# A change to a kernel

A Trainium2 kernel in Tile for eight cores. Each change is traced through the code before it is run; then its result is given, and at the end why.

## The inputs

From the reference program:

~~~python
kernel_name = 'mk_adaln_d1_jaxref_r8_443441'
~~~

The reference program's inputs, by name, type and shape, before any split over the cores:

~~~text
L0_attn_hidden_states: bfloat16 [8, 512, 128]
L0_attn_Wq: bfloat16 [128, 1024]
L0_attn_Wk: bfloat16 [128, 1024]
L0_attn_Wv: bfloat16 [128, 1024]
L0_attn_Wo: bfloat16 [1024, 128]
L0_attn_rel_bias: bfloat16 [32, 16]
L0_ffn_Wg: bfloat16 [8, 128]
L0_ffn_W1: bfloat16 [8, 352, 128]
L0_ffn_W2: bfloat16 [8, 352, 128]
L0_ffn_W3: bfloat16 [8, 128, 352]
L0_c: bfloat16 [8, 128]
L0_wmod: bfloat16 [128, 768]
~~~

## The kernel

This version passes the check below. Lines that stand in the diff are not repeated here, as marked.

~~~python
import numpy as np
from concourse import mybir
import concourse.bass as bass
F = mybir.dt.float32
FR = mybir.dt.float32r
BF = mybir.dt.bfloat16
U32 = mybir.dt.uint32
A = mybir.AluOpType
AF = mybir.ActivationFunctionType
AX = mybir.AxisListType
S, D, H, DK, E, HID = 512, 128, 16, 64, 8, 352
NB, MAXD = 32, 128
SHIFT = 20.0
NEARW = 308
GL = 435
def input_shard_spec():
    ax = ("core_a", "core_b", "hbm")
    return {"L0_attn_hidden_states": (ax, None, None), "L0_c": (ax, None)}
def _bucket(rp):
    rp = np.asarray(rp)
    nb = NB // 2
    ret = (rp > 0).astype(np.int32) * nb
    a = np.abs(rp)
    me = nb // 2
    f = np.maximum(a, 1).astype(np.float32)
    large = me + (np.log(f / np.float32(me)) / np.float32(np.log(MAXD / me)) * np.float32(nb - me)).astype(np.int32)
    large = np.minimum(large, nb - 1)
    return ret + np.where(a < me, a, large)
def _consts():
    n = np.arange(GL)
    oh = np.zeros((NB, GL), np.float32)
    oh[_bucket(217 - n), n] += 1.0
    oh[15] -= 1.0
    dl = np.zeros((NB, 128), np.float32)
    dl[31] += 1.0
    dl[15] -= 1.0
    rel = np.concatenate([oh, dl], 1)
    sel = np.zeros((E, E, 128), np.float32)
    for e in range(E):
        sel[e, e] = 1.0
    return rel, sel.reshape(E, E * 128), np.eye(128, dtype=np.float32)
def low_cols(j):
    return max(0, 128 * j - 90)
def near_end(j):
    return min(S, 128 * j + 218)
def kernel(tc, ins, outs):
    nc = tc.nc
    rel_np, sel_np, eye_np = _consts()
    rel_d = nc.inline_tensor(rel_np, name="c_rel")
    sel_d = nc.inline_tensor(sel_np, name="c_sel")
    eye_d = nc.inline_tensor(eye_np, name="c_eye")
    gscr = nc.dram_tensor("g_scratch", [H, GL], F)
    x_in, c_in = ins["L0_attn_hidden_states"], ins["L0_c"]
    PE, ACT, DVE, POOL = (
        mybir.EngineType.PE,
        mybir.EngineType.Activation,
        mybir.EngineType.DVE,
        mybir.EngineType.Pool,
# ... lines 59 to 70 stand in the diff
        nc.sync.dma_start(eye[:], eye_d[:, :])
        wmod_b = sb.tile([128, 768], BF, name="wmod_b")
        nc.scalar.dma_start(wmod_b[:], ins["L0_wmod"][:, :])
        wq = sb.tile([128, 1024], BF, name="wq")
        nc.sync.dma_start(wq[:], ins["L0_attn_Wq"][:, :])
        wkk = sb.tile([128, 1024], BF, name="wkk")
        nc.sync.dma_start(wkk[:], ins["L0_attn_Wk"][:, :])
        wv = sb.tile([128, 1024], BF, name="wv")
        nc.sync.dma_start(wv[:], ins["L0_attn_Wv"][:, :])
        relc = sb.tile([NB, GL + 128], F, name="relc")
        nc.gpsimd.dma_start(relc[:], rel_d[:, :])
        rb_b = sb.tile([NB, H], BF, name="rb_b")
        nc.gpsimd.dma_start(rb_b[:], ins["L0_attn_rel_bias"][:, :])
        shiftc = sb.tile([128, 1], F, name="shiftc")
# ... lines 85 to 94 stand in the diff
        ot = sb.tile([128, 8, S], FR, name="ot")
        x2 = sb.tile([128, 4, 128], F, name="x2")
        def layernorm(src, tag):
            st = wk.tile([128, 4, 6], F, name="st")
            mv = wk.tile([128, 4, 2], F, name="mv")
            for c in range(4):
                nc.vector.bn_stats(st[:, c, :], src[:, c, :])
                nc.vector.bn_aggr(mv[:, c, :], st[:, c, :])
            rs = wk.tile([128, 4], F, name="rs")
            nc.scalar.activation(rs[:], mv[:, :, 1], AF.Ln, bias=epsc[:, 0:1])
            rstd = wk.tile([128, 4], F, name="rstd")
            nc.scalar.activation(rstd[:], rs[:], AF.Exp, scale=-0.5)
            xh = wk.tile([128, 4, 128], F, name="xh")
            for c in range(4):
                nc.vector.tensor_scalar(xh[:, c, :], src[:, c, :], mv[:, c, 0:1], rstd[:, c : c + 1], op0=A.subtract, op1=A.mult)
            return xh
        xh = layernorm(x_b, "1")
        cf = wk.tile([128, 1], F, name="cf")
        nc.vector.tensor_copy(cf[:], c_b[:])
        e1 = wk.tile([128, 1], F, name="e1")
        ab = wk.tile([128, 1], F, name="ab")
        nc.vector.scalar_tensor_tensor(ab[:], cf[:], -1.0, cf[:], op0=A.mult, op1=A.max)
        nc.scalar.activation(e1[:], ab[:], AF.Exp, scale=-1.0)
        num = wk.tile([128, 1], F, name="num")
        ge = wk.tile([128, 1], F, name="ge")
        nc.vector.tensor_scalar(ge[:], cf[:], 0.0, None, op0=A.is_ge)
        om = wk.tile([128, 1], F, name="om")
        nc.vector.tensor_scalar(om[:], e1[:], -1.0, 1.0, op0=A.mult, op1=A.add)
        nc.vector.scalar_tensor_tensor(num[:], om[:], ge[:, 0:1], e1[:], op0=A.mult, op1=A.add)
        den = wk.tile([128, 1], F, name="den")
        nc.vector.tensor_scalar(den[:], e1[:], 1.0, None, op0=A.add)
        rden = wk.tile([128, 1], F, name="rden")
        nc.vector.reciprocal(rden[:], den[:])
        sc_ = wk.tile([128, 1], F, name="sc_")
# ... lines 129 to 150 stand in the diff
        )
        hh = sb.tile([128, S], BF, name="hh")
        hl = sb.tile([128, S], BF, name="hl")
        hhr = sb.tile([128, S], BF, name="hhr")
        hlr = sb.tile([128, S], BF, name="hlr")
# ... lines 156 to 165 stand in the diff
        nc.sync.dma_start(gscr[:, :], gsb[:])
# ... lines 167 to 174 stand in the diff
        gn_ = wk.tile([128, 2, 128], F, name="gn_")
        nc.vector.tensor_scalar(gn_[:], gpv, -1.0, 0.25, op0=A.mult, op1=A.max)
        ga_ = wk.tile([128, 2, 128], F, name="ga_")
        nc.vector.tensor_tensor(ga_[:], gn_[:], gpv, op=A.max)
        nc.vector.scalar_tensor_tensor(gB[:], sg2[:], -1.0, ga_[:], op0=A.add, op1=A.mult)
        def load_eb(i):
            t = ebp.tile([128, 2, NEARW], F, name="eb")
# ... lines 182 to 443 stand in the diff
~~~

## The check

Each version is built for the chip and then run in the instruction-level simulator with its race detector on. The run must end, and the outputs must be finite and agree with the reference within bounds. A version can fail by a data race, a semaphore race, a deadlock, NaN or inf, wrong values, a read of memory that it has not written, or a refusal by the build. The simulator fills memory that was never written with NaN and refuses most reads of bytes that still belong to an earlier tile. Tile gives a tile its slot at its first write; tiles of one tag take their slots in the order in which the code first writes them, while other ready work may be reordered; a deadlock over slots is found when the kernel is built.

## Change 1, to the kernel above

~~~diff
--- before.py
+++ after.py
@@ -59,12 +59,12 @@
     )
     with tc.sbuf_pool(name="sb", bufs=1) as sb, tc.sbuf_pool(name="wk", bufs=1) as wk, tc.sbuf_pool(
         name="nz", bufs=2
-    ) as nz, tc.sbuf_pool(name="fw", bufs=3) as fw, tc.psum_pool(
+    ) as nz, tc.sbuf_pool(name="fw", bufs=5) as fw, tc.psum_pool(
         name="ps", bufs=1
-    ) as ps, tc.sbuf_pool(name="ebp", bufs=3) as ebp, tc.sbuf_pool(name="pp", bufs=6) as pp:
+    ) as ps, tc.sbuf_pool(name="ebp", bufs=4) as ebp, tc.sbuf_pool(name="pp", bufs=9) as pp:
         nc.scalar.preload_act_table_set("natural_log_exp_and_others")
         x_b = sb.tile([128, 4, 128], BF, name="x_b")
-        nc.sync.dma_start(x_b[:], x_in[0].rearrange("(p c) d -> p c d", c=4))
+        nc.sync.dma_start(x_b[:].rearrange("p (h c) d -> p h c d", h=2), x_in[0].rearrange("(h p c) d -> p h c d", h=2, c=2))
         c_b = sb.tile([128, 1], BF, name="c_b")
         nc.scalar.dma_start(c_b[:], c_in[0:1, :].rearrange("o d -> d o"))
         eye = sb.tile([128, 128], F, name="eye")
@@ -85,10 +85,12 @@
         nc.vector.memset(shiftc[:], -SHIFT)
         epsc = sb.tile([128, 1], F, name="epsc")
         nc.vector.memset(epsc[:], 1e-5)
+        nhalf = sb.tile([128, 2], F, name="nhalf")
+        nc.vector.memset(nhalf[:], -0.5)
         vt = sb.tile([128, 4, 8, 3, 64], FR, name="vt")
         nc.gpsimd.memset(vt[:, :, :, 1, :].bitcast(F), 1.0)
-        iot = sb.tile([128, 4, E], F, name="iot")
-        nc.gpsimd.iota(iot[:], pattern=[[0, 4], [1, E]], base=0, channel_multiplier=0, allow_small_or_imprecise_dtypes=True)
+        iot = sb.tile([128, 2, E], F, name="iot")
+        nc.gpsimd.iota(iot[:], pattern=[[0, 2], [1, E]], base=0, channel_multiplier=0, allow_small_or_imprecise_dtypes=True)
         modv = sb.tile([128, 4], F, name="modv")
         gB = sb.tile([128, 2, 128], F, name="gB")
         clow = sb.tile([128, H], F, name="clow")
@@ -129,22 +131,29 @@
         nc.vector.tensor_mul(sc_[:], num[:], rden[:])
         sc = wk.tile([128, 1], F, name="sc")
         nc.vector.tensor_mul(sc[:], sc_[:], cf[:])
-        scB = wk.tile([128, 128], F, name="scB")
-        nc.vector.tensor_copy(scB[:], sc[:, 0:1].to_broadcast([128, 128]))
-        wmod = sb.tile([128, 768], F, name="wmod")
-        nc.gpsimd.tensor_copy(wmod[:], wmod_b[:])
+        scp = wk.tile([128, 3], BF, name="scp")
+        nc.vector.tensor_copy(scp[:, 0:1], sc[:])
+        scr1 = wk.tile([128, 1], F, name="scr1")
+        nc.vector.tensor_tensor(scr1[:], sc[:], scp[:, 0:1], op=A.subtract)
+        nc.vector.tensor_copy(scp[:, 1:2], scr1[:])
+        scr2 = wk.tile([128, 1], F, name="scr2")
+        nc.vector.tensor_tensor(scr2[:], scr1[:], scp[:, 1:2], op=A.subtract)
+        nc.vector.tensor_copy(scp[:, 2:3], scr2[:])
         mp = ps.tile([128, 512], F, name="mp", tag="m")
         for n, i in enumerate((0, 1, 3, 4)):
-            nc.tensor.matmul(mp[:, n : n + 1], wmod[:, i * 128 : (i + 1) * 128], sc[:], start=True, stop=True)
+            for k in range(3):
+                nc.tensor.matmul(
+                    mp[:, n : n + 1], wmod_b[:, i * 128 : (i + 1) * 128], scp[:, k : k + 1], start=(k == 0), stop=(k == 2)
+                )
         nc.vector.tensor_copy(modv[:], mp[:, 0:4])
         nc.vector.tensor_scalar(modv[:, 1:4:2], modv[:, 1:4:2], 1.0, None, op0=A.add)
-        hT = ps.tile([128, S], F, name="hT", tag="ao")
+        hT = ps.tile([128, S], F, name="hT", tag="g", bufs=3)
         for c in range(4):
             nc.tensor.transpose(hT[:, c * 128 : (c + 1) * 128], xh[:, c, :], eye[:])
         h32 = wk.tile([128, S], F, name="h32")
         nc.scalar.activation(
-            h32[:].rearrange("d (p c) -> d c p", c=4),
-            hT[:].rearrange("d (c p) -> d c p", c=4),
+            h32[:].rearrange("d (h p c) -> d h c p", h=2, c=2),
+            hT[:].rearrange("d (h c p) -> d h c p", h=2, c=2),
             AF.Identity,
             bias=modv[:, 0:1],
             scale=modv[:, 1:2],
@@ -156,10 +165,10 @@
         nc.vector.tensor_copy(hh[:], h32[:])
         nc.vector.tensor_tensor(hl[:], h32[:], hh[:], op=A.subtract)
         nc.scalar.copy(hhr[:], hh[:, ::-1])
-        nc.gpsimd.tensor_copy(hlr[:], hl[:, ::-1])
+        nc.vector.tensor_copy(hlr[:], hl[:, ::-1])
         rb = wk.tile([NB, H], F, name="rb")
         nc.gpsimd.tensor_copy(rb[:], rb_b[:])
-        gps = ps.tile([H, GL], F, name="gps", tag="ao")
+        gps = ps.tile([H, GL], F, name="gps", tag="g", bufs=3)
         nc.tensor.matmul(gps[:], rb[:], relc[:, 0:GL], start=True, stop=True)
         gsb = wk.tile([H, GL], F, name="gsb")
         nc.scalar.activation(gsb[:], gps[:], AF.Exp)
@@ -167,8 +176,18 @@
         mp2 = ps.tile([128, 512], F, name="mp2", tag="m")
         nc.tensor.matmul(mp2[:, 256:272], relc[:, GL : GL + 128], rb[:], start=True, stop=True)
         nc.vector.tensor_scalar(clow[:], mp2[:, 256:272], -SHIFT, None, op0=A.add)
+        scB = wk.tile([128, 3, 128], BF, name="scB")
+        for k in range(3):
+            nc.vector.tensor_copy(scB[:, k, :], scp[:, k : k + 1].to_broadcast([128, 128]))
         for n, i in enumerate((2, 5)):
-            nc.tensor.matmul(mp2[:, n * 128 : n * 128 + 128], scB[:], wmod[:, i * 128 : (i + 1) * 128], start=True, stop=True)
+            for k in range(3):
+                nc.tensor.matmul(
+                    mp2[:, n * 128 : n * 128 + 128],
+                    scB[:, k, :],
+                    wmod_b[:, i * 128 : (i + 1) * 128],
+                    start=(k == 0),
+                    stop=(k == 2),
+                )
         gpv = mp2[:, 0:256].rearrange("p (n d) -> p n d", n=2)
         sg2 = wk.tile([128, 2, 128], F, name="sg2")
         nc.vector.tensor_scalar(sg2[:], gpv, 0.0, 2.0, op0=A.is_ge, op1=A.mult)
@@ -182,262 +201,333 @@
             g0 = gscr[2 * i : 2 * i + 2, :]
             nc.sync.dma_start(t[:], bass.AP(tensor=g0.tensor, offset=g0.offset, ap=[[1, 128], [GL, 2], [1, NEARW]]))
             return t
-        ebs = {0: load_eb(0), 1: load_eb(1)}
+        ebs = {(0, 0): load_eb(0), (0, 1): load_eb(1)}
         wo_b = sb.tile([128, 8, 128], BF, name="wo_b")
         nc.sync.dma_start(wo_b[:], ins["L0_attn_Wo"].rearrange("(c p) d -> p c d", p=128))
         selr_f = sb.tile([E, E, 128], F, name="selr_f")
         nc.sync.dma_start(selr_f[:], sel_d.rearrange("a (b c) -> a b c", b=E))
         wg_b = sb.tile([E, 128], BF, name="wg_b")
         nc.sync.dma_start(wg_b[:], ins["L0_ffn_Wg"][:, :])
-        w3b = sb.tile([128, E, HID], BF, name="w3b")
-        nc.sync.dma_start(w3b[:], ins["L0_ffn_W3"].rearrange("e d h -> d e h"))
+        w3t = sb.tile([128, 3, E, 128], BF, name="w3t")
         w1t = sb.tile([128, E * HID], BF, name="w1t")
         w2t = sb.tile([128, E * HID], BF, name="w2t")
         nc.sync.dma_start_transpose(w1t[:], ins["L0_ffn_W1"].rearrange("e h d -> (e h) d"))
         nc.sync.dma_start_transpose(w2t[:], ins["L0_ffn_W2"].rearrange("e h d -> (e h) d"))
+        for u, h0 in enumerate((0, 128, 256)):
+            hs = min(128, HID - h0)
+            nc.sync.dma_start_transpose(
+                w3t[0:hs, u, :, :].rearrange("h e d -> h (e d)"),
+                ins["L0_ffn_W3"].rearrange("e d h -> (e d) h")[:, h0 : h0 + hs],
+            )
         wo_r = sb.tile([128, 8, 128], FR, name="wo_r")
         nc.gpsimd.tensor_copy(wo_r[:], wo_b[:])
         selr = sb.tile([E, E, 128], BF, name="selr")
-        eyeb = sb.tile([128, 128], BF, name="eyeb")
-        nc.gpsimd.tensor_copy(eyeb[:], eye[:])
+        wgf = wk.tile([E, 128], F, name="wgf")
+        nc.gpsimd.tensor_copy(wgf[:], wg_b[:])
         nc.gpsimd.tensor_copy(selr[:], selr_f[:])
         qk_hi = sb.tile([128, 8, 2, S], BF, name="qk_hi")
         qk_lo = sb.tile([128, 8, 2, S], BF, name="qk_lo")
-        tags = ["sp", "sp", "pv"]
-        nproj = [0]
-        def ptile():
-            t = tags[nproj[0] % 3]
-            nproj[0] += 1
-            return ps.tile([128, 2, S], F, name="prj", tag=t, bufs=2 if t == "sp" else 1)
-        with tc.manual_schedule(engines={PE}):
-            def proj_qk(i):
-                pj = ptile()
-                for m, (w, hs_) in enumerate(((wq, (hh, hl)), (wkk, (hhr, hlr)))):
-                    for n in range(2):
-                        nc.tensor.matmul(pj[:, m, :], w[:, i * 128 : (i + 1) * 128], hs_[n][:], start=(n == 0), stop=(n == 1))
-                nc.scalar.copy(qk_hi[:, i, :, :], pj[:])
-                nc.vector.tensor_tensor(qk_lo[:, i, :, :], pj[:], qk_hi[:, i, :, :], op=A.subtract)
-            def proj_v(j):
-                pj = ptile()
-                rev = slice((3 - j) * 128, (4 - j) * 128)
-                for half in range(2):
-                    for n, src in enumerate((hhr, hlr)):
-                        nc.tensor.matmul(
-                            pj[:, half, :], src[:, rev], wv[:, half * 512 : (half + 1) * 512], start=(n == 0), stop=(n == 1)
-                        )
-                src = pj[:].rearrange("p a (h u d) -> p (a h) u d", u=2, d=64)
-                if j % 2:
-                    nc.vector.tensor_copy(vt[:, j, :, 0:3:2, :], src)
-                else:
-                    nc.scalar.copy(vt[:, j, :, 0:3:2, :], src)
-            proj_qk(0)
-            for j in range(4):
-                proj_v(j)
-            for i in range(1, 8):
-                proj_qk(i)
-        Ps = {}
-        pvt = {}
-        ozt = {}
-        def scores(i, j):
-            sp = ps.tile([128, 2, S], F, name="sp", tag="sp", bufs=2)
-            hi, lo = qk_hi, qk_lo
-            for n, (kk, qq) in enumerate(((hi, hi), (lo, hi), (hi, lo))):
+        NQ = S // 2
+        def gtile(shape, name, dt=F):
+            return ps.tile(shape, dt, name=name, tag="g", bufs=3)
+        def proj_qk(i):
+            for m, (w, hs_) in enumerate(((wq, (hh, hl)), (wkk, (hhr, hlr)))):
+                pj = gtile([128, S], "prj")
+                for n in range(2):
+                    nc.tensor.matmul(pj[:], w[:, i * 128 : (i + 1) * 128], hs_[n][:], start=(n == 0), stop=(n == 1))
+                nc.scalar.copy(qk_hi[:, i, m, :], pj[:])
+                nc.vector.tensor_tensor(qk_lo[:, i, m, :], pj[:], qk_hi[:, i, m, :], op=A.subtract)
+        def proj_v(j, half):
+            pj = gtile([128, S], "prv")
+            rev = slice((3 - j) * 128, (4 - j) * 128)
+            for n, src in enumerate((hhr, hlr)):
+                nc.tensor.matmul(pj[:], src[:, rev], wv[:, half * 512 : (half + 1) * 512], start=(n == 0), stop=(n == 1))
+            srcv = pj[:].rearrange("p (h u d) -> p h u d", u=2, d=64)
+            dst = vt[:, j, half * 4 : half * 4 + 4, 0:3:2, :]
+            if j % 2:
+                nc.vector.tensor_copy(dst, srcv)
+            else:
+                nc.scalar.copy(dst, srcv)
+        Ps, pvt, ozt = {}, {}, {}
+        JORD = {0: (1, 0, 2, 3), 1: (1, 3, 2, 0)}
+        def scores(s, j):
+            h, i = s
+            q0 = h * NQ
+            sp = ps.tile([128, 2, NQ], F, name="sp", tag="sp", bufs=4)
+            for n, (kk, qq) in enumerate(((qk_hi, qk_hi), (qk_lo, qk_hi), (qk_hi, qk_lo))):
                 for a in range(2):
                     r = slice(a * 64, a * 64 + 64)
                     nc.tensor.matmul(
                         sp[:, a, :],
                         kk[r, i, 1, (3 - j) * 128 : (4 - j) * 128],
-                        qq[r, i, 0, :],
-                        start=(n == 0),
+                        qq[r, i, 0, q0 : q0 + NQ],
+                        start=(n == 0 and a == 0),
                         stop=(n == 2),
+                        skip_group_check=True,
                     )
-            P = pp.tile([128, 2, S], FR, name="P")
-            lc, ne = low_cols(j), near_end(j)
-            if lc:
-                for a in range(2):
+            P = pp.tile([128, 2, NQ], FR, name="P")
+            lc = min(max(low_cols(j) - q0, 0), NQ)
+            ne = min(max(near_end(j) - q0, 0), NQ)
+            for a in range(2):
+                if lc:
                     nc.scalar.activation(
                         P[:, a, 0:lc], sp[:, a, 0:lc], AF.Exp, bias=clow[:, 2 * i + a : 2 * i + a + 1], scale=0.25
                     )
-            nc.scalar.activation(P[:, :, lc:S], sp[:, :, lc:S], AF.Exp, bias=shiftc[:, 0:1], scale=0.25)
-            m0 = lc - 128 * j + 90
-            eng = nc.vector if j in (0, 3) else nc.gpsimd
-            eng.tensor_tensor(
-                P[:, :, lc:ne], P[:, :, lc:ne].bitcast(F), ebs[i][:, :, m0 : m0 + ne - lc], op=A.mult
-            )
-            Ps[i, j] = P
-        def pv(i, j):
-            if j == 0:
-                pvt[i] = ps.tile([128, 2, S], F, name="pv", tag="pv", bufs=1)
-            P = Ps.pop((i, j))
+            if lc < NQ:
+                nc.scalar.activation(P[:, :, lc:NQ], sp[:, :, lc:NQ], AF.Exp, bias=shiftc[:, 0:1], scale=0.25)
+            if ne > lc:
+                m0 = q0 + lc - 128 * j + 90
+                eng = nc.vector if (h, j) in ((0, 0), (1, 3)) else nc.gpsimd
+                eng.tensor_tensor(
+                    P[:, :, lc:ne], P[:, :, lc:ne].bitcast(F), ebs[s][:, :, m0 : m0 + ne - lc], op=A.mult
+                )
+            Ps[s, j] = P
+        def pv(s):
+            h, i = s
+            t = ps.tile([128, 2, NQ], F, name="pv", tag="m")
+            for n, j in enumerate(JORD[h]):
+                P = Ps.pop((s, j))
+                for a in range(2):
+                    nc.tensor.matmul(
+                        t[:, a, :],
+                        vt[:, j, i, a : a + 2, :].rearrange("p u d -> p (u d)"),
+                        P[:, a, :],
+                        start=(n == 0 and a == 0),
+                        stop=(n == 3),
+                        skip_group_check=True,
+                    )
+            pvt[s] = t
+        def evac(s):
+            t = pvt.pop(s)
+            oz = nz.tile([128, NQ], F, name="oz")
+            lnz = nz.tile([128, NQ], F, name="lnz")
             for a in range(2):
-                nc.tensor.matmul(pvt[i][:, a, :], vt[:, j, i, a : a + 2, :].rearrange("p u d -> p (u d)"), P[:, a, :], start=(j == 0), stop=(j == 3))
-            if j == 3:
-                oz = nz.tile([128, S], F, name="oz")
-                lnz = nz.tile([128, S], F, name="lnz")
-                for a in range(2):
-                    o, z = a * 64, 64 - a * 64
-                    nc.scalar.activation(lnz[o : o + 64, :], pvt[i][z : z + 64, a, :], AF.Ln)
-                    nc.vector.tensor_copy(oz[o : o + 64, :], pvt[i][o : o + 64, a, :])
-                ozt[i] = (oz, lnz)
-        def norm(i):
-            oz, rz = ozt.pop(i)
+                o, z = a * 64, 64 - a * 64
+                nc.scalar.activation(lnz[o : o + 64, :], t[z : z + 64, a, :], AF.Ln)
+                nc.vector.tensor_copy(oz[o : o + 64, :], t[o : o + 64, a, :])
+            ozt[s] = (oz, lnz)
+        def norm(s):
+            h, i = s
+            oz, rz = ozt.pop(s)
             nc.scalar.activation(rz[:], rz[:], AF.Exp, scale=-1.0)
             nc.vector.tensor_tensor(
-                ot[:, i, :].rearrange("k (c p) -> k p c", c=4),
-                oz[:].rearrange("k (p c) -> k p c", c=4),
-                rz[:].rearrange("k (p c) -> k p c", c=4),
+                ot[:, i, h * NQ : (h + 1) * NQ].rearrange("k (c p) -> k p c", c=2),
+                oz[:].rearrange("k (p c) -> k p c", c=2),
+                rz[:].rearrange("k (p c) -> k p c", c=2),
                 op=A.mult,
             )
-        ao = ps.tile([128, 4, 128], F, name="ao", tag="ao")
-        def wo_mm(i):
-            for c in range(4):
+        aos = {}
+        def wo_mm(h):
+            ao = gtile([128, 2, 128], "ao")
+            for i in range(8):
+                for c in range(2):
+                    nc.tensor.matmul(
+                        ao[:, c, :],
+                        ot[:, i, h * NQ + c * 128 : h * NQ + (c + 1) * 128],
+                        wo_r[:, i, :],
+                        start=(i == 0 and c == 0),
+                        stop=(i == 7),
+                        skip_group_check=True,
+                    )
+            aos[h] = ao
+        h2f = sb.tile([128, S], F, name="h2f")
+        h2b = sb.tile([128, S], BF, name="h2b")
+        wT = sb.tile([E, S], BF, name="wT")
+        wgT = wk.tile([128, E], F, name="wgT")
+        def wg_prep():
+            t = gtile([128, E], "wgp")
+            nc.tensor.transpose(t[:], wgf[:], eye[0:E, 0:E])
+            nc.vector.tensor_copy(wgT[:], t[:])
+        xh2s, h2ps, scss, wts = {}, {}, {}, {}
+        def ln2_a(h):
+            ao = aos.pop(h)
+            cs = slice(2 * h, 2 * h + 2)
+            tmp = nz.tile([128, 2, 128], F, name="tmp")
+            nc.vector.tensor_tensor(tmp[:], ao[:], gB[:, 0:1, :].to_broadcast([128, 2, 128]), op=A.mult)
+            nc.vector.tensor_tensor(x2[:, cs, :], tmp[:], x_b[:, cs, :], op=A.add)
+            st = nz.tile([128, 2, 6], F, name="st2")
+            mv = nz.tile([128, 2, 2], F, name="mv2")
+            for c in range(2):
+                nc.vector.bn_stats(st[:, c, :], x2[:, 2 * h + c, :])
+                nc.vector.bn_aggr(mv[:, c, :], st[:, c, :])
+            rs = nz.tile([128, 2], F, name="rs2")
+            nc.vector.tensor_scalar(rs[:], mv[:, :, 1], 1e-5, None, op0=A.add)
+            rstd = nz.tile([128, 2], F, name="rstd2")
+            nc.gpsimd.tensor_tensor(rstd[:], rs[:], nhalf[:], op=A.pow)
+            xh2 = nz.tile([128, 2, 128], F, name="xh2")
+            for c in range(2):
+                nc.vector.tensor_scalar(
+                    xh2[:, c, :], x2[:, 2 * h + c, :], mv[:, c, 0:1], rstd[:, c : c + 1], op0=A.subtract, op1=A.mult
+                )
+            xh2s[h] = xh2
+        def ln2_b(h):
+            xh2 = xh2s.pop(h)
+            t = gtile([128, NQ], "hT2")
+            for c in range(2):
+                nc.tensor.transpose(t[:, c * 128 : (c + 1) * 128], xh2[:, c, :], eye[:])
+            hs_ = slice(h * NQ, (h + 1) * NQ)
+            nc.vector.tensor_scalar(h2f[:, hs_], t[:], modv[:, 3:4], modv[:, 2:3], op0=A.mult, op1=A.add)
+            nc.vector.tensor_copy(h2b[:, hs_], h2f[:, hs_])
+        def router_a(h):
+            t = gtile([128, 2, E], "scp2")
+            for c in range(2):
                 nc.tensor.matmul(
-                    ao[:, c, :],
-                    ot[:, i, c * 128 : (c + 1) * 128],
-                    wo_r[:, i, :],
-                    start=(i == 0 and c == 0),
-                    stop=(i == 7),
-                    skip_group_check=True,
-                )
-        w3t = sb.tile([128, 24, 128], BF, name="w3t")
-        chunks = [(e, h0, min(128, HID - h0)) for e in range(E) for h0 in (0, 128, 256)]
-        def w3_group(g):
-            tp = ps.tile([128, 8, 128], BF, name="tp", tag="m")
-            for u in range(8):
-                e, h0, hs = chunks[g * 8 + u]
-                nc.tensor.transpose(tp[0:hs, u, :], w3b[:, e, h0 : h0 + hs], eyeb[:])
-            for u in range(8):
-                e, h0, hs = chunks[g * 8 + u]
-                nc.vector.tensor_copy(w3t[0:hs, g * 8 + u, :], tp[0:hs, u, :])
-        LAG = 2
-        with tc.manual_schedule(engines={PE, ACT, DVE}):
-            batches = [(i, h) for i in range(8) for h in range(2)]
-            for b in range(16 + LAG):
-                if b < 16:
-                    i, h = batches[b]
-                    if h == 0 and i + 2 < 8:
-                        ebs[i + 2] = load_eb(i + 2)
-                    scores(i, 2 * h)
-                    scores(i, 2 * h + 1)
-                if b >= LAG:
-                    i, h = batches[b - LAG]
-                    pv(i, 2 * h)
-                    pv(i, 2 * h + 1)
-                    if h == 0 and i >= 1:
-                        norm(i - 1)
-                    if h == 1 and i >= 1:
-                        wo_mm(i - 1)
-                    if h == 1 and i in (3, 4, 5):
-                        w3_group(i - 3)
-            norm(7)
-            wo_mm(7)
-        dums = wk.tile([128, 1], F, name="dums")
-        nc.scalar.activation(dums[:], epsc[:], AF.Silu)
-        tmp = wk.tile([128, 4, 128], F, name="tmp", tag="tt")
-        nc.vector.tensor_tensor(tmp[:], ao[:], gB[:, 0:1, :].to_broadcast([128, 4, 128]), op=A.mult)
-        nc.vector.tensor_tensor(x2[:], tmp[:], x_b[:], op=A.add)
-        xh2 = layernorm(x2, "2")
-        hT2 = ps.tile([128, S], F, name="hT2", tag="m")
-        for c in range(4):
-            nc.tensor.transpose(hT2[:, c * 128 : (c + 1) * 128], xh2[:, c, :], eye[:])
-        h2f = sb.tile([128, S], F, name="h2f")
-        nc.scalar.activation(h2f[:], hT2[:], AF.Identity, bias=modv[:, 2:3], scale=modv[:, 3:4])
-        h2b = sb.tile([128, S], BF, name="h2b")
-        nc.vector.tensor_copy(h2b[:], h2f[:])
-        rt = ps.tile([128, 512], F, name="rt", tag="ao")
-        wgf = wk.tile([E, 128], F, name="wgf")
-        nc.gpsimd.tensor_copy(wgf[:], wg_b[:])
-        nc.tensor.transpose(rt[:, 64 : 64 + E], wgf[:], eye[0:E, 0:E])
-        wgT = wk.tile([128, E], F, name="wgT")
-        nc.vector.tensor_copy(wgT[:], rt[:, 64 : 64 + E])
-        scp = rt[:, 0:32].rearrange("p (c e) -> p c e", c=4)
-        for c in range(4):
-            nc.tensor.matmul(scp[:, c, :], h2f[:, c * 128 : (c + 1) * 128], wgT[:], start=True, stop=True)
-        scs = wk.tile([128, 4, E], F, name="scs")
-        nc.vector.tensor_copy(scs[:], scp)
-        m8 = wk.tile([128, 4, 8], F, name="m8")
-        i8 = wk.tile([128, 4, 8], U32, name="i8")
-        for c in range(4):
-            nc.vector.max(m8[:, c, :], scs[:, c, :])
-            nc.vector.max_index(i8[:, c, :], m8[:, c, :], scs[:, c, :])
-        idf = wk.tile([128, 4, 2], F, name="idf")
-        nc.vector.tensor_copy(idf[:], i8[:, :, 0:2])
-        mk0 = wk.tile([128, 4, E], F, name="mk0")
-        mk1 = wk.tile([128, 4, E], F, name="mk1")
-        nc.vector.tensor_tensor(mk0[:], iot[:], idf[:, :, 0:1].to_broadcast([128, 4, E]), op=A.is_equal)
-        nc.vector.tensor_tensor(mk1[:], iot[:], idf[:, :, 1:2].to_broadcast([128, 4, E]), op=A.is_equal)
-        mk = wk.tile([128, 4, E], F, name="mk")
-        nc.vector.tensor_tensor(mk[:], mk0[:], mk1[:], op=A.add)
-        wt = wk.tile([128, 4, E], F, name="wt")
-        nc.vector.tensor_tensor(wt[:], mk[:], scs[:], op=A.mult)
-        wtp = ps.tile([E, S], F, name="wtp", tag="m")
-        for c in range(4):
-            nc.tensor.transpose(wtp[:, c * 128 : (c + 1) * 128], wt[:, c, :], eye[:])
-        wT = sb.tile([E, S], BF, name="wT")
-        nc.vector.tensor_copy(wT[:], wtp[:])
-        y = ps.tile([128, 4, 128], F, name="y", tag="ao")
-        gus, xws, acts = {}, {}, {}
-        def gate(ci):
-            e, h0, hs = chunks[ci]
+                    t[:, c, :], h2f[:, h * NQ + c * 128 : h * NQ + (c + 1) * 128], wgT[:], start=True, stop=True
+                )
+            scs = nz.tile([128, 2, E], F, name="scs")
+            nc.vector.tensor_copy(scs[:], t[:])
+            m8 = nz.tile([128, 2, 8], F, name="m8")
+            i8 = nz.tile([128, 2, 8], U32, name="i8")
+            for c in range(2):
+                nc.vector.max(m8[:, c, :], scs[:, c, :])
+                nc.vector.max_index(i8[:, c, :], m8[:, c, :], scs[:, c, :])
+            idf = nz.tile([128, 2, 2], F, name="idf")
+            nc.vector.tensor_copy(idf[:], i8[:, :, 0:2])
+            mk0 = nz.tile([128, 2, E], F, name="mk0")
+            mk1 = nz.tile([128, 2, E], F, name="mk1")
+            nc.vector.tensor_tensor(mk0[:], iot[:], idf[:, :, 0:1].to_broadcast([128, 2, E]), op=A.is_equal)
+            nc.vector.tensor_tensor(mk1[:], iot[:], idf[:, :, 1:2].to_broadcast([128, 2, E]), op=A.is_equal)
+            mk = nz.tile([128, 2, E], F, name="mk")
+            nc.vector.tensor_tensor(mk[:], mk0[:], mk1[:], op=A.add)
+            wt = nz.tile([128, 2, E], F, name="wt")
+            nc.vector.tensor_tensor(wt[:], mk[:], scs[:], op=A.mult)
+            wts[h] = wt
+        def router_b(h):
+            wt = wts.pop(h)
+            t = gtile([E, NQ], "wtp")
+            for c in range(2):
+                nc.tensor.transpose(t[:, c * 128 : (c + 1) * 128], wt[:, c, :], eye[:])
+            nc.vector.tensor_copy(wT[:, h * NQ : (h + 1) * NQ], t[:])
+        chunks = [(e, u, h0, min(128, HID - h0)) for e in range(E) for u, h0 in enumerate((0, 128, 256))]
+        gus, xws, acts, ys = {}, {}, {}, {}
+        def gate(h, ci):
+            e, u, h0, hs = chunks[ci]
             col = e * HID + h0
-            t = tags[ci % 3]
-            gu = ps.tile([128, 2, S], F, name="gu", tag=t, bufs=2 if t == "sp" else 1)
-            nc.tensor.matmul(gu[0:hs, 0, :], w1t[:, col : col + hs], h2b[:], start=True, stop=True)
-            sg = fw.tile([128, S], BF, name="sg")
+            gu = ps.tile([128, 2, NQ], F, name="gu", tag="sp", bufs=4)
+            nc.tensor.matmul(
+                gu[0:hs, 0, :], w1t[:, col : col + hs], h2b[:, h * NQ : (h + 1) * NQ], start=True, stop=True, skip_group_check=True
+            )
+            sg = fw.tile([128, NQ], BF, name="sg")
             nc.scalar.activation(sg[0:hs, :], gu[0:hs, 0, :], AF.Silu)
-            gus[ci] = (gu, sg)
-        def wbx(e):
-            wb = ps.tile([128, S], F, name="wb", tag="m")
-            nc.tensor.matmul(wb[:], selr[:, e, :], wT[:], start=True, stop=True)
-            wbs = fw.tile([128, S], BF, name="wbs")
+            gus[h, ci] = (gu, sg)
+        def wbx(h, e):
+            wb = gtile([128, NQ], "wb")
+            nc.tensor.matmul(wb[:], selr[:, e, :], wT[:, h * NQ : (h + 1) * NQ], start=True, stop=True)
+            wbs = fw.tile([128, NQ], BF, name="wbs")
             nc.scalar.copy(wbs[:], wb[:])
-            xw = fw.tile([128, S], BF, name="xw")
-            nc.gpsimd.tensor_tensor(xw[:], wbs[:], h2b[:], op=A.mult)
-            xws[e] = xw
-        def upm(ci):
-            e, h0, hs = chunks[ci]
+            xw = fw.tile([128, NQ], BF, name="xw")
+            nc.gpsimd.tensor_tensor(xw[:], wbs[:], h2b[:, h * NQ : (h + 1) * NQ], op=A.mult)
+            xws[h, e] = xw
+        def upm(h, ci):
+            e, u, h0, hs = chunks[ci]
             col = e * HID + h0
-            gu, sg = gus.pop(ci)
-            nc.tensor.matmul(gu[0:hs, 1, :], w2t[:, col : col + hs], xws[e][:], start=True, stop=True)
-            act = fw.tile([128, S], BF, name="act")
+            gu, sg = gus.pop((h, ci))
+            nc.tensor.matmul(
+                gu[0:hs, 1, :], w2t[:, col : col + hs], xws[h, e][:], start=False, stop=True, skip_group_check=True
+            )
+            act = fw.tile([128, NQ], BF, name="act")
             nc.vector.tensor_tensor(act[0:hs, :], gu[0:hs, 1, :], sg[0:hs, :], op=A.mult)
-            acts[ci] = act
-        def ymm(ci):
-            e, h0, hs = chunks[ci]
-            act = acts.pop(ci)
-            for c in range(4):
+            acts[h, ci] = act
+        def ymm(h, ci):
+            e, u, h0, hs = chunks[ci]
+            if ci == 0:
+                ys[h] = ps.tile([128, 2, 128], F, name="y", tag="m")
+            act = acts.pop((h, ci))
+            for c in range(2):
                 nc.tensor.matmul(
-                    y[:, c, :],
+                    ys[h][:, c, :],
                     act[0:hs, c * 128 : (c + 1) * 128],
-                    w3t[0:hs, ci, :],
+                    w3t[0:hs, u, e, :],
                     start=(ci == 0 and c == 0),
                     stop=(ci == 23),
                     skip_group_check=True,
                 )
-        with tc.manual_schedule(engines={PE, ACT, DVE, POOL}):
-            gate(0)
-            gate(1)
-            wbx(0)
-            wbx(1)
-            for ci in range(24):
-                if ci % 3 == 0 and ci and ci // 3 + 1 < E:
-                    wbx(ci // 3 + 1)
-                if ci + 2 < 24:
-                    gate(ci + 2)
-                upm(ci)
-                if ci >= 2:
-                    ymm(ci - 2)
-            ymm(22)
-            ymm(23)
-        t2 = wk.tile([128, 4, 128], F, name="t2", tag="tt")
-        nc.vector.tensor_tensor(t2[:], y[:], gB[:, 1:2, :].to_broadcast([128, 4, 128]), op=A.mult)
-        mine = sb.tile([128, 4, 128], BF, name="mine")
-        nc.vector.tensor_tensor(mine[:], t2[:], x2[:], op=A.add)
-        every = sb.tile([128, 8, 512], BF, name="every")
-        with tc.collective(replica_groups=[list(range(8))], shared_outs=[every[:]], sems=1) as cc:
-            (recv,) = cc.sems
-            cc.remote_dma_broadcast_einops(
-                every[:], mine[:].rearrange("p c d -> p (c d)"), remote_sem=recv, repeat="R p f -> S p R f"
+        mine = sb.tile([128, 2, 2, 128], BF, name="mine")
+        def ffn_step(h, k):
+            if k == 0:
+                gate(h, 0)
+                gate(h, 1)
+                wbx(h, 0)
+                wbx(h, 1)
+            if k % 3 == 0 and k and k // 3 + 1 < E:
+                wbx(h, k // 3 + 1)
+            if k + 2 < 24:
+                gate(h, k + 2)
+            if k < 24:
+                upm(h, k)
+            if k >= 2:
+                ymm(h, k - 2)
+        def finish_half(h):
+            y = ys.pop(h)
+            t2 = nz.tile([128, 2, 128], F, name="t2")
+            nc.vector.tensor_tensor(t2[:], y[:], gB[:, 1:2, :].to_broadcast([128, 2, 128]), op=A.mult)
+            nc.vector.tensor_tensor(mine[:, h, :, :], t2[:], x2[:, 2 * h : 2 * h + 2, :], op=A.add)
+        every = [sb.tile([128, 8, 256], BF, name=f"every{h}") for h in range(2)]
+        def exchange(h):
+            with tc.collective(replica_groups=[list(range(8))], shared_outs=[every[h][:]], sems=1) as cc:
+                (recv,) = cc.sems
+                cc.remote_dma_broadcast_einops(
+                    every[h][:],
+                    mine[:, h, :, :].rearrange("p c d -> p (c d)"),
+                    remote_sem=recv,
+                    repeat="R p f -> S p R f",
+                )
+                cc.wait_inc(recv, 16, acquire=[every[h][:]])
+            nc.sync.dma_start(
+                outs[0][:, h * NQ : (h + 1) * NQ, :].rearrange("r (p c) d -> p r (c d)", c=2), every[h][:]
             )
-            cc.wait_inc(recv, 16, acquire=[every[:]])
-        nc.sync.dma_start(outs[0].rearrange("r (p c) d -> p r (c d)", c=4), every[:])
+        SL = [(h, i) for h in range(2) for i in range(8)]
+        with tc.manual_schedule(engines={PE, ACT}):
+            proj_qk(0)
+            proj_qk(1)
+            for j in JORD[0]:
+                proj_v(j, 0)
+            for n in range(17):
+                s = SL[n] if n < 16 else None
+                ps_ = SL[n - 1] if n >= 1 else None
+                if s and n + 2 < 16:
+                    ebs[SL[n + 2]] = load_eb(SL[n + 2][1])
+                if s:
+                    for j in JORD[s[0]]:
+                        scores(s, j)
+                if n < 6:
+                    proj_qk(n + 2)
+                if n in (1, 2):
+                    proj_v(2 * n - 2, 1)
+                    proj_v(2 * n - 1, 1)
+                if ps_:
+                    pv(ps_)
+                    evac(ps_)
+                    norm(ps_)
+                if n == 5:
+                    wg_prep()
+                if n == 9:
+                    wo_mm(0)
+                    ln2_a(0)
+                if n == 10:
+                    ln2_b(0)
+                if n == 11:
+                    router_a(0)
+                if n == 12:
+                    router_b(0)
+        dums = wk.tile([128, 1], F, name="dums")
+        with tc.manual_schedule(engines={PE, ACT}):
+            nc.scalar.activation(dums[:], ot[:, 7, NQ : NQ + 1].bitcast(F), AF.Silu)
+            for k in range(26):
+                ffn_step(0, k)
+                if k == 2:
+                    wo_mm(1)
+                    ln2_a(1)
+                if k == 8:
+                    ln2_b(1)
+                if k == 12:
+                    router_a(1)
+                if k == 17:
+                    router_b(1)
+            finish_half(0)
+        exchange(0)
+        with tc.manual_schedule(engines={PE, ACT}):
+            for k in range(26):
+                ffn_step(1, k)
+            finish_half(1)
+        exchange(1)
~~~

### Trace

1. The diff, hunk by hunk.
 - Pools: `fw` goes 3 to 5 bufs, `ebp` 3 to 4, `pp` 6 to 9. The `x_b` load is regrouped as `(h p c)`.
 - `nhalf` is new; `iot` becomes `[128, 2, E]`.
 - The modulation matmuls take a three-part bf16 split `scp`. `hT` and `gps` move to PSUM tag `g`, 3 bufs.
 - `hlr` moves to the Vector engine; `scB` becomes three bf16 parts.
 - W3 arrives by DMA transpose.
 - Projection, scores, PV, Wo, norm, router and FFN are redone per half of 256 queries, with PSUM tags `sp` (4), `g` (3), `m` (1).
 - Two exchanges replace one.

2. PSUM space. `sp` is `[128, 2, 256]` fp32 = 2048 bytes, one bank, times 4. `g` holds tiles of at most 2048 bytes, times 3. `m` is one bank. 4 + 3 + 1 = 8 banks, which fits exactly.

3. Token order. `x_b[:, 2h+c]` holds token 256h + 2p + c. `h32` is written through `"d (h p c) -> d h c p"`, so its columns are in token order. `norm` writes `ot` column 256h + 128c + p, and `wo_mm(h)` reads those 128 columns into partition p. The output uses `(p c)` with c=2. The mapping agrees.

4. Modulation. `scp` columns 0, 1, 2 are written before the matmuls. Each column of `mp` opens with `start=(k == 0)`. That clears bits over the bank but not data, and the earlier column's group has already ended. `mp2` follows the same pattern, its 256:272 columns finished first. Values survive.

5. Score masks. h=0, j=1: lc=38, ne=256, m0=0, width 218. h=0, j=2: lc=166, ne=256, m0=0, width 90. h=0, j=3: lc=256, so only the `clow` exponent runs and no product. h=1, j=1: lc=0, ne=90, m0=256-128+90=218, ending at 308 = `NEARW`. h=1, j=0: ne=0, only the shifted exponent. Every column of P is written and `eb` stays in bounds.

6. Slots. In trip n, four new P tiles join four of the previous slice, 8 against 9. `eb` holds slices n, n+1, n+2, 3 against 4. FFN: `gu` holds k, k+1, k+2, 3 against 4; `act` and `sg` hold 3 against 5. `pv` in tag `m` is read by `evac` in the same trip; the last one is evacuated before `y` is first written at k=2, and `finish_half(0)` reads y before the second y. Could the PE/ACT order close a cycle? ACT's exponents follow the order of the scores, and `pv(s-1)` depends on earlier exponents and products. No cycle appears.

7. Writers before readers. `proj_v(j, 0)` for all j precedes trip 0 and covers heads i 0 to 3. Half 1 comes in trips 1 and 2, before `pv` of i=4 in trip 5. `proj_qk(n+2)` comes before its scores. `w3t` with u=2 is written on 96 partitions and read on 96. `wgT` is made in trip 5 and read in trip 11.

8. FFN accumulation. `gate` writes `gu[0:hs, 0, :]` with `start=True`, clearing the bits of the bank on the quadrants of hs (128 or 96, both whole quadrants). `upm` uses `start=False` on the other columns of the same bank, so it overwrites. Contraction is 128 in both, one row tile. `ymm` and `wo_mm` start once per bank and cover disjoint columns. These close.

9. Scores in one bank. Before, `sp` was `[128, 2, S]`: a=0 took one 2 KiB bank and a=1 the next. Now `sp = ps.tile([128, 2, NQ], ...)` puts a=0 at bytes 0 to 1023 and a=1 at 1024 to 2047 of a single bank. The operands are `kk[r, i, 1, ...]` and `qq[r, i, 0, ...]` with `r = slice(a * 64, a * 64 + 64)`: contraction of 64 rows starting at partition 0 for a=0 and at 64 for a=1. The two are different row tiles of the array, writing all 128 output partitions of one bank.

10. Does anything order those two? Trip 0, j=1: n=0 issues a=0 (start), then a=1 (no start), then n=1 a=0, a=1, and so on, alternating row tiles back to back in the PE queue. The Trainium skill's PSUM page says different row tiles may not access one bank at the same time, that software must synchronise them, and that doing so raises a collision on the chip. Its TensorE page says matmuls on distinct row groups run concurrently, starts about 4 ns apart; their ordered starts and ends do not prevent overlapping writes. Could Tile insert a wait? Its same-bank ordering covers pairs of different engines; for two TensorE instructions it gives queue order only, with row tiles named as the exception. `manual_schedule` keeps the order and the printed lines add no wait. The suspicion stands.

11. The same pattern elsewhere: `pv` contracts 128 partitions for both a, so one row tile. `wbx` contracts 8 rows alone in its bank. `router_a` contracts 128. Only `scores` mixes row tiles.

12. Remaining places. `nc.gpsimd.tensor_tensor(... op=A.pow)` has SBUF operands, so the PSUM ban is respected; the Trainium skill does not say whether pow is accepted there. `ln2_b` uses `tensor_scalar` on one PSUM input, which is allowed. The W3 transposes are 2-byte, with 128 or 96 as the transposed width, all on the sync queue. The exchanges use separate `every[h]` tiles and each waits 16. `dums` reads `ot[:, 7, 256]`, written by the last `norm`, which keeps Silu after the exponents.

13. Weighing. Arithmetic, slots and bits close. The fault met first is the score matmuls of row tiles 0 and 64 writing one bank with no wait between, in the first slice and every later one. The forecast is a PSUM bank conflict, with the residual doubt whether the checker treats two TensorE row tiles as unordered.

Verdict before the run: it fails with a data race (chance of passing: 33 in 100).

### Result

The version failed with a data race.

~~~text
concourse.bass_interp.WorkerRaceCondition: Worker process crashed during simulation: 1 (exit code 1), 2 (exit code 1), 3 (exit code 1), 4 (exit code 1), 5 (exit code 1), 6 (exit code 1), 7 (exit code 1), 8 (exit code 1)
Worker 1 raised bass_rust.PsumBankConflict: PSUM bank conflict (core 0): PE WRITE(sp_326) and the earlier PE WRITE(sp_326) both use PSUM bank 4, partitions 0-31, and nothing orders them: the earlier instruction is PE instruction #76 and engine PE is only synchronized with PE instructions through #66. PSUM collision: two Tensor Engine matmuls from different row tiles (stationary operands at SBUF partitions 0 and 64, tiling mode 64x128) write the same PSUM bank quadrant (partitions 0-127 and 0-127) without ordering. The PE array runs different row tiles of one tiling mode concurrently; on trn2 t [cut]
Prior Instruction I-327 :  PE Matmult out=[dt.float32@sp_326_set:[[512, 128], [1, 256]]] in=[dt.bfloat16@qk_hi_277_set:[[8192, 64], [1, 256]], dt.bfloat16@qk_hi_277_set+768:[[8192, 64], [1, 128]]] start_tensor_calc=True stop_tensor_calc=False tile_size=(64, 128) tile_position=(0, 0) ldweights=False  layer=timed_kernel
Current Instruction I-328 :  PE Matmult out=[dt.float32@sp_326_set+256:[[512, 128], [1, 256]]] in=[dt.bfloat16@qk_hi_277_set+524288:[[8192, 64], [1, 256]], dt.bfloat16@qk_hi_277_set+525056:[[8192, 64], [1, 128]]] start_tensor_calc=False stop_tensor_calc=False tile_size=(64, 128) tile_position=(64, 0) ldweights=False  layer=timed_kernel
Prior Instruction Traceback:
File "kernel.py", line 492, in kernel
scores(s, j)
File "kernel.py", line 260, in scores
nc.tensor.matmul(
Fi
~~~

## Trying a fix

Steps 9 and 10 found it: I-327 (tile_position (0, 0)) and I-328 ((64, 0)) write bank 4 of `sp_326`, unordered. A repair can give each `a` its own bank. Separate one-bank tiles keep tag `sp` at 4 banks, with enough slots for `gu`.

~~~diff
--- before.py
+++ after.py
@@ -254,15 +254,14 @@
             h, i = s
             q0 = h * NQ
-            sp = ps.tile([128, 2, NQ], F, name="sp", tag="sp", bufs=4)
+            sps = [ps.tile([128, NQ], F, name=f"sp{a}", tag="sp", bufs=4) for a in range(2)]
             for n, (kk, qq) in enumerate(((qk_hi, qk_hi), (qk_lo, qk_hi), (qk_hi, qk_lo))):
                 for a in range(2):
                     r = slice(a * 64, a * 64 + 64)
                     nc.tensor.matmul(
-                        sp[:, a, :],
+                        sps[a][:],
                         kk[r, i, 1, (3 - j) * 128 : (4 - j) * 128],
                         qq[r, i, 0, q0 : q0 + NQ],
-                        start=(n == 0 and a == 0),
+                        start=(n == 0),
                         stop=(n == 2),
-                        skip_group_check=True,
                     )
             P = pp.tile([128, 2, NQ], FR, name="P")
@@ -272,8 +271,8 @@
                 if lc:
                     nc.scalar.activation(
-                        P[:, a, 0:lc], sp[:, a, 0:lc], AF.Exp, bias=clow[:, 2 * i + a : 2 * i + a + 1], scale=0.25
+                        P[:, a, 0:lc], sps[a][:, 0:lc], AF.Exp, bias=clow[:, 2 * i + a : 2 * i + a + 1], scale=0.25
                     )
-            if lc < NQ:
-                nc.scalar.activation(P[:, :, lc:NQ], sp[:, :, lc:NQ], AF.Exp, bias=shiftc[:, 0:1], scale=0.25)
+                if lc < NQ:
+                    nc.scalar.activation(P[:, a, lc:NQ], sps[a][:, lc:NQ], AF.Exp, bias=shiftc[:, 0:1], scale=0.25)
             if ne > lc:
                 m0 = q0 + lc - 128 * j + 90
~~~

Two live tiles never share a bank, so row tiles 0 and 64 write apart; a reused slot waits for the exponents that read it. Each tile opens with its own `start=(n == 0)`. Space stays 4 + 3 + 1 = 8 banks, and one `scores` call needs two of four slots, so no slot cycle appears. The residual risk is a later fault, hidden so far, in the router, FFN or the two exchanges. Chance of passing: 70 in 100.

The patched version passed the check.

The run confirms that one bank per `a` removes the conflict and that no other fault stops the check; the patched version was not run on a chip. The patch cures the fault. Separate banks are one repair and not the only one: a wait that orders the two row tiles would also satisfy the rule. The patch gives up the single shifted exponent over both `a`, which becomes two instructions, and the four `sp` slots now hold two `scores` calls instead of four. The halves, the `g` tag and the two exchanges stay.

## Why change 1 failed

The Trainium skill's PSUM page gives the deciding rule: different row tiles may not access one bank at once, and software must order them. Queue order does not. Before the change, `[128, 2, S]` put the two `a` slices in separate banks, which protected these matmuls. A chip would be harmed too: that page reports error 1004 at four or more columns per matmul, and these have 256.

The trace in hindsight. The forecast was right, and by the real cause. Steps 9 and 10 decided it, and both hold.

A false statement in step 1 does not bear on the fault. It counts the projection among the parts redone per half of 256 queries, but `proj_qk` still fills all 512 columns of `pj = gtile([128, S], "prj")`, and the `half` of `proj_v` splits the columns of `wv`. The numbers of steps 2, 5 and 6 recount correctly: eight banks, mask windows ending at 308, eight P tiles against 9.

The first result settles the doubt in step 13 about the checker. The patched version keeps the `pow` line of step 12 and passed, so the build accepts that line and the outputs made with it stay within the bounds.

To carry over. Check whether matmuls of different row tiles, whose operands start at different partitions (here 0 and 64), write one 2 KiB PSUM bank with no wait between them. A PSUM tile that shrinks until two slices share a bank can bring this about, even though the slices are disjoint columns.
